# Per-part store semaphores for the three bf16 parts of K and Q in the projection phase

A Trainium2 kernel in raw Bass, reviewed for correctness before it was run.

## The reference

~~~python
import numpy as np
import jax
import jax.numpy as jnp
def _softmax(x, axis=-1):
    return jax.nn.softmax(x, axis=axis)
def _gelu(x):
    return jax.nn.gelu(x, approximate=True)
def _silu(x):
    return jax.nn.silu(x)
def _sigmoid(x):
    return jax.nn.sigmoid(x)
def _layernorm(x, axis=-1, eps=1e-05):
    m = jnp.mean(x, axis=axis, keepdims=True)
    v = jnp.var(x, axis=axis, keepdims=True)
    return (x - m) / jnp.sqrt(v + eps)
def _scatter_add(tgt, idx, src, axis=0):
    return tgt.at[idx].add(src)
def _segment_sum(src, seg, n):
    return jax.ops.segment_sum(src, seg, n)
kernel_name = 'mk_adaln_d1_jaxref_r4_19d30b'
def setup_inputs(seed: int=0):
    np.random.seed(seed)
    _w = jnp.asarray
    def _L0_attn_setup():
        import jax, jax.numpy as jnp
        import numpy as np
        import math
        N_HEAD = 16
        HEAD_QKV = 256
        WM_DECAY_LENGTH = 512
        WM_DECAY_RATE = 1.0
        WM_ECHOIC = 16
        def decay_weight_matrix(n):
            dl = WM_DECAY_LENGTH - WM_ECHOIC + 1
            nums = jnp.linspace(0.0, 1.0, dl)
            decay_values = 1.0 - jnp.power(nums, 1.0 / (np.e * WM_DECAY_RATE))
            decay_values = jnp.concatenate([jnp.ones(WM_ECHOIC - 1), decay_values])
            decay_values = decay_values[:n]
            idx = jnp.arange(n)[:, None] - jnp.arange(n)[None, :]
            mat = decay_values[jnp.clip(idx, 0, n - 1)]
            return jnp.tril(mat).astype(jnp.float32)
        key = jax.random.key(seed)
        k1, k2, k3 = jax.random.split(key, 3)
        B, T, C = (2, 512, 256)
        x = jax.random.normal(k1, (B, T, C), dtype=jnp.float32)
        W_attn = jax.random.normal(k2, (C, 3 * HEAD_QKV), dtype=jnp.float32) * (1.0 / math.sqrt(C))
        W_proj = jax.random.normal(k3, (HEAD_QKV, C), dtype=jnp.float32) * (1.0 / math.sqrt(HEAD_QKV))
        return {'x': x, 'W_attn': W_attn, 'W_proj': W_proj}
    _L0_attn_in = _L0_attn_setup()
    def _L0_ffn_setup():
        import jax, jax.numpy as jnp
        import numpy as np
        ALPHA = 1.0
        key = jax.random.key(seed)
        ks = jax.random.split(key, 7)
        B, S, IN, OUT = (8, 2048, 256, 256)
        RANK, DDIM, UDIM = (4, 100, 50)
        return {'hidden_states': jax.random.normal(ks[0], (B, S, IN), dtype=jnp.float32), 'W': jax.random.normal(ks[1], (OUT, IN), dtype=jnp.float32) * 0.02, 'b': jax.random.normal(ks[2], (OUT,), dtype=jnp.float32) * 0.02, 'lora_down': jax.random.normal(ks[3], (RANK, DDIM), dtype=jnp.float32) * 0.1, 'lora_up': jax.random.normal(ks[4], (UDIM, RANK), dtype=jnp.float32) * 0.1, 'down_aux': jax.random.normal(ks[5], (DDIM, IN), dtype=jnp.float32) * 0.03, 'up_aux': jax.random.normal(ks[6], (OUT, UDIM), dtype=jnp.float32) * 0.03}
    _L0_ffn_in = _L0_ffn_setup()
    _L0_c = _w((lambda *s: np.random.randn(*s).astype(np.float32) * 0.05)(1, 256))
    _L0_wmod = _w((lambda *s: np.random.randn(*s).astype(np.float32) * 0.05)(256, 6 * 256) * 256 ** (-0.5))
    _d = {'L0_attn_x': _L0_attn_in['x'], 'L0_attn_W_attn': _L0_attn_in['W_attn'], 'L0_attn_W_proj': _L0_attn_in['W_proj'], 'L0_ffn_W': _L0_ffn_in['W'], 'L0_ffn_b': _L0_ffn_in['b'], 'L0_ffn_lora_down': _L0_ffn_in['lora_down'], 'L0_ffn_lora_up': _L0_ffn_in['lora_up'], 'L0_ffn_down_aux': _L0_ffn_in['down_aux'], 'L0_ffn_up_aux': _L0_ffn_in['up_aux'], 'L0_c': _L0_c, 'L0_wmod': _L0_wmod}
    _x0 = _d['L0_attn_x']
    _d['L0_attn_x'] = jax.random.normal(jax.random.fold_in(jax.random.key(seed), 1), (1, 4096, 256), dtype=_x0.dtype)
    del _x0
    return _d
def reference(L0_attn_x, L0_attn_W_attn, L0_attn_W_proj, L0_ffn_W, L0_ffn_b, L0_ffn_lora_down, L0_ffn_lora_up, L0_ffn_down_aux, L0_ffn_up_aux, L0_c, L0_wmod):
    def _L0_attn_ref(x, W_attn, W_proj):
        import jax, jax.numpy as jnp
        import numpy as np
        import math
        N_HEAD = 16
        HEAD_QKV = 256
        WM_DECAY_LENGTH = 512
        WM_DECAY_RATE = 1.0
        WM_ECHOIC = 16
        def decay_weight_matrix(n):
            dl = WM_DECAY_LENGTH - WM_ECHOIC + 1
            nums = jnp.linspace(0.0, 1.0, dl)
            decay_values = 1.0 - jnp.power(nums, 1.0 / (np.e * WM_DECAY_RATE))
            decay_values = jnp.concatenate([jnp.ones(WM_ECHOIC - 1), decay_values])
            decay_values = decay_values[:n]
            idx = jnp.arange(n)[:, None] - jnp.arange(n)[None, :]
            mat = decay_values[jnp.clip(idx, 0, n - 1)]
            return jnp.tril(mat).astype(jnp.float32)
        B, T, C = x.shape
        hd = HEAD_QKV // N_HEAD
        qkv = x @ W_attn
        q, k, v = jnp.split(qkv, 3, axis=-1)
        q = q.reshape(B, T, N_HEAD, hd).transpose(0, 2, 1, 3)
        k = k.reshape(B, T, N_HEAD, hd).transpose(0, 2, 1, 3)
        v = v.reshape(B, T, N_HEAD, hd).transpose(0, 2, 1, 3)
        att = jnp.einsum('bhqd,bhkd->bhqk', q, k) * (1.0 / math.sqrt(hd))
        causal = jnp.tril(jnp.ones((T, T), dtype=bool))
        att = jnp.where(causal, att, -jnp.inf)
        att = jax.nn.softmax(att, axis=-1)
        att = att * decay_weight_matrix(T)
        y = jnp.einsum('bhqk,bhkd->bhqd', att, v)
        y = y.transpose(0, 2, 1, 3).reshape(B, T, HEAD_QKV)
        return y @ W_proj
    def _L0_ffn_ref(hidden_states, W, b, lora_down, lora_up, down_aux, up_aux):
        import jax, jax.numpy as jnp
        import numpy as np
        ALPHA = 1.0
        lilora_weight = up_aux @ (lora_up @ (lora_down @ down_aux))
        base = jnp.einsum('bsi,oi->bso', hidden_states, W) + b
        delta = jnp.einsum('bsi,oi->bso', hidden_states, lilora_weight)
        return base + ALPHA * delta
    x = L0_attn_x
    mod = (_silu(L0_c) @ L0_wmod).reshape(L0_c.shape[0], 6, 1, -1)
    sa, ca, ga, sb, cb, gb = (mod[:, 0], mod[:, 1], mod[:, 2], mod[:, 3], mod[:, 4], mod[:, 5])
    ga = (2 * (ga >= 0) - 1) * jnp.maximum(jnp.abs(ga), 0.25)
    gb = (2 * (gb >= 0) - 1) * jnp.maximum(jnp.abs(gb), 0.25)
    h = _layernorm(x, axis=-1) * (1 + ca) + sa
    x = x + ga * _L0_attn_ref(h, L0_attn_W_attn, L0_attn_W_proj)
    h = _layernorm(x, axis=-1) * (1 + cb) + sb
    x = x + gb * _L0_ffn_ref(h, L0_ffn_W, L0_ffn_b, L0_ffn_lora_down, L0_ffn_lora_up, L0_ffn_down_aux, L0_ffn_up_aux)
    return x
_drawn_inputs = setup_inputs
def setup_inputs(seed=0):
    import zlib
    import numpy as np
    out = dict(_drawn_inputs(seed))
    spreads = {}
    factors = {'L0_attn_W_attn': 4.512,
     'L0_attn_W_proj': 4.462,
     'L0_ffn_b': 200.0,
     'L0_ffn_lora_down': 8.0,
     'L0_ffn_lora_up': 8.0,
     'L0_ffn_down_aux': 8.0,
     'L0_ffn_up_aux': 8.0,
     'L0_ffn_W': 8.0}
    for name, (base, spread) in spreads.items():
        noise = np.random.default_rng([zlib.crc32(name.encode()), seed]).standard_normal(out[name].shape)
        drawn = base * np.exp(spread * noise) if base else spread * noise
        out[name] = jnp.asarray(drawn.astype(out[name].dtype))
    for name, factor in factors.items():
        out[name] = (out[name] * factor).astype(out[name].dtype)
    return out
~~~

## The kernel before

This version passed the check below.

Parts that the change does not touch are left out, as marked.

~~~python
import concourse.bass as bass
from concourse import mybir
from contextlib import ExitStack
def kernel_body(nc, x, w_attn, w_proj, ffn_wT, ffn_b, lora_downT, lora_upT, down_aux, up_auxT,
                            cond_cols, w_mod, ident_in, causal_in, decay_cols, out):
    fp32 = mybir.dt.float32
    bf16 = mybir.dt.bfloat16
    ALU = mybir.AluOpType
    ACT = mybir.ActivationFunctionType
    AX_X = mybir.AxisListType.X
    P = 128
    T, C = x.shape
    CH = C // P
    NT = T // P
    NH, HD = 16, 16
    PARTS = 3
    PAIRS = [(0, 0), (0, 1), (0, 2), (1, 0), (1, 1), (2, 0)]
    SROWS = len(PAIRS) * HD
    G = 4
    GT = G * P
    NG = NT // G
    EPS = 1e-5
    BANK = 512
    CW = 2 * BANK
    RING = 3
    WIN = 5
    VR = 8
    SCORE_SCALE = -0.25
    SUM_LIMIT = 1e37
    def chunks(i):
        return -(-(i + 1) * P // CW)
    def chunk_keys(i, c):
        n = (i + 1) * P
        return max(0, n - CW * (c + 1)), n - CW * c
    def blocks(i):
        return min(WIN, i + 1)
    def jobs(i):
        nb = blocks(i)
        return [(0, min(3, nb))] + ([(3, nb)] if nb > 3 else [])
    NCMAX = chunks(NT - 1)
    first_multi = min(i for i in range(NT) if chunks(i) > 1)
    chunk_base = [0]
    for i in range(NT):
        chunk_base.append(chunk_base[-1] + NH * chunks(i))
    older_base = [0]
    for i in range(NT):
        older_base.append(older_base[-1] + NH * (chunks(i) - 1))
    jobs_base = [0]
    for i in range(NT):
        jobs_base.append(jobs_base[-1] + len(jobs(i)) * NH)
    class Unit:
        def __init__(self, i, q, s):
            self.i, self.q, self.s = i, q, s
            self.h = q * 3 + s
            self.nc = chunks(i)
            self.buf = (i * NH + s) % RING
            self.jobs = jobs(i)
        def chunk(self, c):
            return self.h * self.nc + (chunk_base[self.i] + c)
        def units(self):
            return self.h + self.i * NH
        def older(self, c):
            return self.h * (self.nc - 1) + (older_base[self.i] + c - 1)
        def place(self, c):
            if self.nc <= 2:
                return (self.i * NH + self.s - c) % RING
            return 0 if c == 0 else 1 + (c - 1) % 2
        def place_free(self, c):
            prev = self.back(1)
            if self.nc == 1:
                n = self.chunk(0) - (RING - 1)
                return None if isinstance(n, int) and n <= 0 else n
            if self.nc == 2:
                return prev.chunk(0) + c
            if c == 0:
                return prev.chunk(0) + 1
            if c <= 2:
                last = max(range(1, prev.nc), key=lambda k: (prev.nc > 2 and k % 2 == c % 2, k))
                return prev.chunk(last) + 1
            return self.chunk(c - 2) + 1
        def slot(self):
            return (self.s - 1) % 3
        def groups_before_reuse(self):
            if isinstance(self.h, int) and self.h < 2:
                return self.i * GROUPS
            return self.q + (self.i * GROUPS + 1 + (self.s - 1) // 3)
        def groups_issued(self):
            if isinstance(self.h, int) and self.h < 2:
                return self.i * GROUPS + self.h
            return self.q + (self.i * GROUPS + (self.s + 2) // 3)
        def all_jobs(self):
            return self.h * len(self.jobs) + jobs_base[self.i]
        def back(self, lag):
            if isinstance(self.q, int):
                h = self.h - lag
                i = self.i
                if h < 0:
                    h, i = h + NH, i - 1
                return Unit(i, h // 3, h % 3) if i >= 0 else None
            s = self.s - lag
            return Unit(self.i, self.q + s // 3, s % 3)
    PEEL = 4
    def tile_units(eng, i, body):
        for h in range(PEEL):
            body(Unit(i, h // 3, h % 3), h)
        with eng.Fori(0, (NH - PEEL) // 3) as k:
            for r in range(3):
                s = PEEL + r
                body(Unit(i, k + s // 3, s % 3), None)
    TLAG = 2
    GROUPS = 1 + (NH - 1) // 3
    def paired(eng, n, body):
        for g in (0, 1):
            body(g, g, 0, g, n - 1 - g)
        with eng.Fori(1, n // 2 - 1) as k:
            for b in range(2):
                body(k * 2 + b, b, k, 2, 2)
        for g in (n - 2, n - 1):
            body(g, g % 2, g // 2, 2, n - 1 - g)
    parts_d = nc.dram_tensor("parts_d", [PARTS, 2, C, T], bf16, kind="Internal").ap()
    v_d = nc.dram_tensor("v_d", [T, C], fp32, kind="Internal").ap()
    y_d = nc.dram_tensor("y_d", [T, C], fp32, kind="Internal").ap()
    x_tiles = x.rearrange("(t p) c -> p t c", p=P)
    v_tiles = v_d.rearrange("(t p) c -> p t c", p=P)
    y_tiles = y_d.rearrange("(t p) c -> p t c", p=P)
    out_tiles = out.rearrange("(t p) c -> p t c", p=P)
    ctx = ExitStack()
    with ctx:
        def sb(name, shape, dt, scope=ctx):
            return scope.enter_context(nc.sbuf_tensor(name, shape, dt))
        def sem(name):
            return ctx.enter_context(nc.semaphore(name))
        k_stack = sb("k_stack", [SROWS, NH, T], bf16)
        ident = sb("ident", [P, P], fp32)
        ident_b = sb("ident_b", [P, P], bf16)
        causal = sb("causal", [P, P], bf16)
        wp_g = sb("wp_g", [P, CH, C], fp32)
        wf_g = sb("wf_g", [P, CH, C], fp32)
        f_bias = sb("f_bias", [P, C], fp32)
        eps_t = sb("eps_t", [P, 1], fp32)
        cond_loaded = sem("cond_loaded")
        wm_loaded = sem("wm_loaded")
        wa_loaded = sem("wa_loaded")
        aux_loaded = sem("aux_loaded")
        x_loaded = [sem(f"x_loaded{b}") for b in range(2)]
        v_step = sem("v_step")
        a_step = sem("a_step")
        pe_step = sem("pe_step")
        stat6_done = sem("stat6_done")
        stats_ready = sem("stats_ready")
        std_ready = sem("std_ready")
        rstd_done = sem("rstd_done")
        xn_ready = sem("xn_ready")
        xnT_ready = sem("xnT_ready")
        hT_by_act = sem("hT_by_act")
        hT_by_dve = sem("hT_by_dve")
        kq_ready = sem("kq_ready")
        v_ready = sem("v_ready")
        kq_out = sem("kq_out")
        v_out = sem("v_out")
        high_ready = sem("high_ready")
        rest1_ready = sem("rest1_ready")
        mid_ready = sem("mid_ready")
        low_ready = sem("low_ready")
        parts_stored = [sem(f"parts_stored{b}") for b in range(2)]
        v_stored = [sem(f"v_stored{b}") for b in range(2)]
        k_loaded = sem("k_loaded")
        s1 = ExitStack()
        with s1:
            w0 = sb("w0", [P, 9 * CH * C], fp32, s1)
            wmod_t = w0[:, 0:6 * CH * C].rearrange("p (h n) -> p h n", h=CH)
            wa = w0[:, 6 * CH * C:].rearrange("p (h n) -> p h n", h=CH)
            wa_f = w0[:, 0:3 * CH * C].rearrange("p (h n) -> p h n", h=CH)
            hT_odd = w0[:, 3 * CH * C:3 * CH * C + CH * GT].rearrange("p (h t) -> p h t", h=CH)
            v_sb = w0[:, 6 * CH * C:6 * CH * C + G * C].rearrange("p (t c) -> p t c", t=G)
            ld_t = sb("ld_t", [100, 4], fp32, s1)
            lu_t = sb("lu_t", [4, 50], fp32, s1)
            da_t = sb("da_t", [100, C], fp32, s1)
            ua_t = sb("ua_t", [50, C], fp32, s1)
            b_row = sb("b_row", [1, C], fp32, s1)
            ones_t = sb("ones_t", [P, P], fp32, s1)
            cnd = sb("cnd", [P, CH], fp32, s1)
            sil = sb("sil", [P, CH], fp32, s1)
            tmp_c = sb("tmp_c", [P, CH], fp32, s1)
            kq32 = sb("kq32", [P, 2, 4, GT], fp32, s1)
            sil_bc = kq32[:, 0, 0, 0:CH * P].rearrange("p (h n) -> p h n", h=CH)
            sh_a = kq32[:, 0, 1, 0:CH * P].rearrange("p (h n) -> p h n", h=CH)
            mod_c = sb("mod_c", [P, 4, CH], fp32, s1)
            gates = sb("gates", [P, 2, C], fp32, s1)
            kq_bias = sb("kq_bias", [P, 4], fp32, s1)
            v_bias = sb("v_bias", [P, C], fp32, s1)
            a2_t = sb("a2_t", [4, C], fp32, s1)
            a3_t = sb("a3_t", [50, C], fp32, s1)
            xs = sb("xs", [P, 2, G, C], fp32, s1)
            sh_b = xs[:, 0, 0, :].rearrange("p (h n) -> p h n", h=CH)
            gsign = xs[:, 0, 2:4, :]
            xn = sb("xn", [P, G, C], fp32, s1)
            st6 = sb("st6", [P, 2, G, 6], fp32, s1)
            mv = sb("mv", [P, 2, G, 2], fp32, s1)
            sd = sb("sd", [P, 2, G], fp32, s1)
            rsd = sb("rsd", [P, 2, G], fp32, s1)
            hT = [sb("hT", [P, CH, GT], fp32, s1)[:], hT_odd]
            part = [sb(f"part{n}", [P, 4, GT], bf16, s1) for n in range(PARTS)]
            pt_ps = s1.enter_context(nc.psum_tensor("pt_ps", [P, CH, GT], fp32))
            kq_ps = s1.enter_context(nc.psum_tensor("kq_ps", [P, 4, GT], fp32))
            v_ps = s1.enter_context(nc.psum_tensor("v_ps", [P, G, C], fp32))
            w_ps = kq_ps
            KQ_OFF = [C, C + P, 0, P]
            SHIFT_A, SCALE_A, SHIFT_B, SCALE_B = range(4)
            MOD_OF = [0, 1, 3, 4]
            wa_d = w_attn.rearrange("(h p) n -> p h n", p=P)
            PE_MOD, PE_GATES, PE_BIAS, PE_A2, PE_A3, PE_LW, PE_FB = range(1, 8)
            V_EPS, V_SIL, V_SH, V_BIAS, V_A2, V_A3, V_WF = 2, 7, 10, 20, 21, 22, 30
            block = s1.enter_context(nc.Block())
            @block.sync
            def _(sp):
                sp.dma_start(cnd[:], cond_cols).then_inc(cond_loaded, 16)
                sp.dma_start(wmod_t, w_mod.rearrange("(h p) n -> p h n", p=P)).then_inc(wm_loaded, 16)
                def load_x(g, b):
                    sp.dma_start(xs[:, b], x_tiles[:, bass.ds(g * G, G), :]).then_inc(x_loaded[b], 16)
                load_x(0, 0)
                for dst, src in ((ident[:], ident_in), (wa, wa_d)):
                    sp.dma_start(dst, src).then_inc(wa_loaded, 16)
                load_x(1, 1)
                for dst, src in ((wp_g[:], w_proj.rearrange("(h p) n -> p h n", p=P)),
                                 (wf_g[:], ffn_wT.rearrange("(h p) n -> p h n", p=P)),
                                 (ld_t[:], lora_downT), (lu_t[:], lora_upT), (da_t[:], down_aux),
                                 (ua_t[:], up_auxT), (b_row[:], ffn_b), (causal[:], causal_in)):
                    sp.dma_start(dst, src).then_inc(aux_loaded, 16)
                sp.wait_ge(xn_ready, 1)
                load_x(2, 0)
                def body(g, b, k, first, last):
                    tok = bass.ds(g * GT, GT)
                    if g + 3 < NG:
                        sp.wait_ge(xn_ready, g + 2)
                        load_x(g + 3, 1 - b)
                    for n, ready in ((0, high_ready), (None, v_out), (1, mid_ready), (2, low_ready)):
                        sp.wait_ge(ready, g + 1)
                        if n is None:
                            sp.dma_start(v_tiles[:, bass.ds(g * G, G), :], v_sb).then_inc(v_stored[b], 16)
                            continue
                        for kq in range(2):
                            sp.dma_start(parts_d[n, kq].rearrange("(m p) t -> p m t", p=P)[:, :, tok],
                                         part[n][:, 2 * kq:2 * kq + 2, :]).then_inc(parts_stored[b], 16)
                    sp.wait_ge(parts_stored[b], (k + 1) * 96)
                    for j, (_, kp) in enumerate(PAIRS):
                        sp.dma_start(k_stack[HD * j:HD * (j + 1), :, tok],
                                     parts_d[kp, 0, :, tok].rearrange("(h d) t -> d h t", d=HD)).then_inc(k_loaded, 16)
                for g in range(NG):
                    body(g, g % 2, g // 2, min(g, 2), min(NG - 1 - g, 2))
                sp.wait_ge(k_loaded, 16 * len(PAIRS) * NG)
                for b in range(2):
                    sp.wait_ge(v_stored[b], 16 * (NG // 2))
            @block.scalar
            def _(act):
                act.wait_ge(cond_loaded, 16)
                nc.scalar.activation(tmp_c[:], cnd[:], ACT.Exp, scale=-1.0).then_inc(a_step, 1)
                act.wait_ge(v_step, V_EPS)
                def std(g, b):
                    act.wait_ge(stats_ready, g + 1)
                    nc.scalar.activation(sd[:, b, :], mv[:, b, :, 1], ACT.Sqrt, bias=eps_t[:, 0:1]).then_inc(std_ready, 1)
                def half_hT(g, b):
                    act.wait_ge(xnT_ready, g + 1)
                    nc.scalar.copy(hT[b][:, 0, :], pt_ps[:, 0, :]).then_inc(hT_by_act, 1)
                std(0, 0)
                half_hT(0, 0)
                std(1, 1)
                def body(g, b, k, first, last):
                    if first >= 2:
                        act.wait_ge(low_ready, g - 1)
                    elif first == 0:
                        act.wait_ge(v_step, V_BIAS)
                    for m in range(4):
                        act.wait_ge(kq_ready, g * 4 + (m + 1))
                        nc.scalar.activation(kq32[:, b, m, :], kq_ps[:, m, :], ACT.Identity, bias=kq_bias[:, m:m + 1]
                                             ).then_inc(kq_out, 1)
                    if last >= 1:
                        if first >= 1:
                            act.wait_ge(v_ready, g)
                        half_hT(g + 1, 1 - b)
                    if first >= 1:
                        act.wait_ge(parts_stored[1 - b], (k + b) * 96)
                    act.wait_ge(kq_out, g * 4 + 4)
                    nc.scalar.copy(part[0][:], kq32[:, b]).then_inc(high_ready, 1)
                    if last >= 2:
                        std(g + 2, b)
                    act.wait_ge(rest1_ready, g + 1)
                    nc.scalar.copy(part[1][:], kq32[:, b]).then_inc(mid_ready, 1)
                paired(act, NG, body)
            @block.gpsimd
            def _(pool):
                def body(g, b, k, first, last):
                    pool.wait_ge(mid_ready, g + 1)
                    nc.gpsimd.tensor_tensor(part[2][:], kq32[:, b], part[1][:], ALU.subtract).then_inc(low_ready, 1)
                paired(pool, NG, body)
            steps = [0]
            @block.vector
            def _(dve):
                def step(ins):
                    steps[0] += 1
                    ins.then_inc(v_step, 1)
                    return steps[0]
                def serial(ins):
                    dve.wait_ge(v_step, step(ins))
                step(nc.vector.memset(ones_t[:], 1.0))
                serial(nc.vector.memset(eps_t[:], EPS))
                assert steps[0] == V_EPS
                dve.wait_ge(a_step, 1)
                serial(nc.vector.tensor_scalar_add(tmp_c[:], tmp_c[:], 1.0))
                serial(nc.vector.reciprocal(tmp_c[:], tmp_c[:]))
                serial(nc.vector.tensor_tensor(sil[:], cnd[:], tmp_c[:], ALU.mult))
                for cc in range(CH):
                    n = step(nc.vector.tensor_scalar(sil_bc[:, cc, :], ones_t[:], sil[:, cc:cc + 1], None, ALU.mult))
                assert n == V_SIL
                def stats(g, b, k):
                    dve.wait_ge(x_loaded[b], (k + 1) * 16)
                    for t in range(G):
                        last = nc.vector.bn_stats(st6[:, b, t, :], xs[:, b, t, :])
                    last.then_inc(stat6_done, 1)
                def means(g, b):
                    for t in range(G):
                        last = nc.vector.bn_aggr(mv[:, b, t, :], st6[:, b, t, :])
                    last.then_inc(stats_ready, 1)
                def normalise(g, b):
                    dve.wait_ge(std_ready, g + 1)
                    nc.vector.reciprocal(rsd[:, b, :], sd[:, b, :]).then_inc(rstd_done, 1)
                    dve.wait_ge(rstd_done, g + 1)
                    for t in range(G):
                        last = nc.vector.tensor_scalar(xn[:, t, :], xs[:, b, t, :], mv[:, b, t, 0:1],
                                                       rsd[:, b, t:t + 1], ALU.subtract, ALU.mult)
                    last.then_inc(xn_ready, 1)
                def half_hT(g, b):
                    dve.wait_ge(xnT_ready, g + 1)
                    nc.vector.tensor_copy(hT[b][:, 1, :], pt_ps[:, 1, :]).then_inc(hT_by_dve, 1)
                stats(0, 0, 0)
                dve.wait_ge(stat6_done, 1)
                means(0, 0)
                dve.wait_ge(stats_ready, 1)
                normalise(0, 0)
                dve.wait_ge(pe_step, PE_MOD)
                serial(nc.vector.tensor_copy(mod_c[:], w_ps[:, 2, 0:8].rearrange("p (v h) -> p v h", h=CH)))
                for cc in range(CH):
                    n = step(nc.vector.tensor_scalar(sh_a[:, cc, :], ones_t[:], mod_c[:, SHIFT_A, cc:cc + 1], None, ALU.mult))
                assert n == V_SH
                for v in (SCALE_A, SCALE_B):
                    serial(nc.vector.tensor_scalar_add(mod_c[:, v, :], mod_c[:, v, :], 1.0))
                dve.wait_ge(pe_step, PE_GATES)
                step(nc.vector.tensor_copy(gates[:].rearrange("p a c -> p (a c)"), w_ps[:, 0, :]))
                dve.wait_ge(wa_loaded, 32)
                for cc in range(CH):
                    step(nc.vector.tensor_scalar(wa_f[:, cc, 0:C], wa[:, cc, 0:C], mod_c[:, SCALE_A, cc:cc + 1],
                                                 SCORE_SCALE, ALU.mult, ALU.mult))
                    step(nc.vector.tensor_scalar(wa_f[:, cc, C:3 * C], wa[:, cc, C:3 * C],
                                                 mod_c[:, SCALE_A, cc:cc + 1], None, ALU.mult))
                half_hT(0, 0)
                stats(1, 1, 0)
                dve.wait_ge(stat6_done, 2)
                means(1, 1)
                dve.wait_ge(pe_step, PE_BIAS)
                step(nc.vector.tensor_copy(kq_bias[:, 0:2], w_ps[:, 2, 0:2]))
                step(nc.vector.tensor_scalar(kq_bias[:, 2:4], w_ps[:, 2, 2:4], SCORE_SCALE, None, ALU.mult))
                serial(nc.vector.tensor_copy(v_bias[:], w_ps[:, 1, 0:C]))
                assert steps[0] == V_BIAS
                def body(g, b, k, first, last):
                    if last >= 1:
                        dve.wait_ge(xnT_ready, g + 1)
                        dve.wait_ge(stats_ready, g + 2)
                        normalise(g + 1, 1 - b)
                    if last >= 2:
                        stats(g + 2, b, k + 1)
                    if last >= 1:
                        if first >= 1:
                            dve.wait_ge(v_ready, g)
                        if last >= 2:
                            dve.wait_ge(stat6_done, g + 3)
                        half_hT(g + 1, 1 - b)
                    if last >= 2:
                        means(g + 2, b)
                    dve.wait_ge(high_ready, g + 1)
                    nc.vector.tensor_tensor(kq32[:, b], kq32[:, b], part[0][:], ALU.subtract).then_inc(rest1_ready, 1)
                    dve.wait_ge(v_ready, g + 1)
                    if first >= 1:
                        dve.wait_ge(v_stored[1 - b], (k + b) * 16)
                    nc.vector.tensor_tensor(v_sb, v_ps[:], v_bias[:].unsqueeze(1).to_broadcast([P, G, C]),
                                            ALU.add).then_inc(v_out, 1)
                paired(dve, NG, body)
                dve.wait_ge(pe_step, PE_A2)
                assert step(nc.vector.tensor_copy(a2_t[:], w_ps[0:4, 3, 0:C])) == V_A2
                dve.wait_ge(pe_step, PE_A3)
                assert step(nc.vector.tensor_copy(a3_t[:], w_ps[0:50, 3, 0:C])) == V_A3
                g2 = gates[:].rearrange("p a c -> p (a c)")
                s2 = gsign.rearrange("p a c -> p (a c)")
                serial(nc.vector.tensor_scalar(s2, g2, 0.0, 2.0, ALU.is_ge, ALU.mult))
                serial(nc.vector.tensor_scalar_add(s2, s2, -1.0))
                serial(nc.vector.tensor_tensor(g2, g2, s2, ALU.mult))
                serial(nc.vector.scalar_tensor_tensor(g2, g2, 0.25, s2, ALU.max, ALU.mult))
                for cc in range(CH):
                    step(nc.vector.tensor_scalar(sh_b[:, cc, :], ones_t[:], mod_c[:, SHIFT_B, cc:cc + 1], None, ALU.mult))
                dve.wait_ge(pe_step, PE_LW)
                for cc in range(CH):
                    serial(nc.vector.tensor_tensor(wf_g[:, cc, :], wf_g[:, cc, :], w_ps[:, 3, C * cc:C * (cc + 1)], ALU.add))
                assert steps[0] == V_WF
                dve.wait_ge(pe_step, PE_FB)
                for cc in range(CH):
                    step(nc.vector.tensor_tensor(wp_g[:, cc, :], wp_g[:, cc, :], gates[:, 0, :], ALU.mult))
                    step(nc.vector.scalar_tensor_tensor(wf_g[:, cc, :], wf_g[:, cc, :], mod_c[:, SCALE_B, cc:cc + 1],
                                                        gates[:, 1, :], ALU.mult, ALU.mult))
                step(nc.vector.tensor_tensor(f_bias[:], w_ps[:, 0, 0:C], gates[:, 1, :], ALU.mult))
                serial(nc.vector.tensor_copy(ident_b[:], ident[:]))
            @block.tensor
            def _(pe):
                def transposes(g):
                    pe.wait_ge(xn_ready, g + 1)
                    for t in range(G):
                        for cc in range(CH):
                            last = nc.tensor.transpose(pt_ps[:, cc, P * t:P * (t + 1)], xn[:, t, P * cc:P * (cc + 1)], ident[:])
                    last.then_inc(xnT_ready, 1)
                pe.wait_ge(wm_loaded, 16)
                pe.wait_ge(v_step, V_SIL)
                for a, v in enumerate(MOD_OF):
                    for hf in range(CH):
                        for cc in range(CH):
                            last = nc.tensor.matmul(w_ps[:, 2, 2 * a + hf:2 * a + hf + 1],
                                                    wmod_t[:, cc, C * v + P * hf:C * v + P * (hf + 1)],
                                                    sil[:, cc:cc + 1], start=(cc == 0), stop=(cc == CH - 1))
                last.then_inc(pe_step, 1)
                for a, v in ((0, 2), (1, 5)):
                    for cc in range(CH):
                        last = nc.tensor.matmul(w_ps[:, 0, C * a:C * (a + 1)], sil_bc[:, cc, :],
                                                wmod_t[:, cc, C * v:C * (v + 1)], start=(cc == 0), stop=(cc == CH - 1))
                last.then_inc(pe_step, 1)
                pe.wait_ge(wa_loaded, 32)
                transposes(0)
                pe.wait_ge(v_step, V_SH)
                for m in range(4):
                    for cc in range(CH):
                        nc.tensor.matmul(w_ps[:, 2, m:m + 1], wa[:, cc, KQ_OFF[m]:KQ_OFF[m] + P],
                                         mod_c[:, SHIFT_A, cc:cc + 1], start=(cc == 0), stop=(cc == CH - 1))
                for cc in range(CH):
                    last = nc.tensor.matmul(w_ps[:, 1, 0:C], sh_a[:, cc, :], wa[:, cc, 2 * C:3 * C],
                                            start=(cc == 0), stop=(cc == CH - 1))
                last.then_inc(pe_step, 1)
                pe.wait_ge(v_step, V_BIAS)
                def body(g, b, k, first, last):
                    pe.wait_ge(hT_by_act, g + 1)
                    pe.wait_ge(hT_by_dve, g + 1)
                    for m in range(4):
                        if first >= 1:
                            pe.wait_ge(kq_out, g * 4 + (m - 3))
                        for cc in range(CH):
                            mm = nc.tensor.matmul(kq_ps[:, m, :], wa_f[:, cc, KQ_OFF[m]:KQ_OFF[m] + P], hT[b][:, cc, :],
                                                  start=(cc == 0), stop=(cc == CH - 1))
                        mm.then_inc(kq_ready, 1)
                    if last >= 1:
                        transposes(g + 1)
                    if first >= 1:
                        pe.wait_ge(v_out, g)
                    for t in range(G):
                        for cc in range(CH):
                            mm = nc.tensor.matmul(v_ps[:, t, :], hT[b][:, cc, P * t:P * (t + 1)], wa_f[:, cc, 2 * C:3 * C],
                                                  start=(cc == 0), stop=(cc == CH - 1))
                    mm.then_inc(v_ready, 1)
                paired(pe, NG, body)
                pe.wait_ge(kq_out, 4 * NG)
                pe.wait_ge(aux_loaded, 128)
                nc.tensor.matmul(w_ps[0:4, 3, 0:C], ld_t[:], da_t[:], start=True, stop=True).then_inc(pe_step, 1)
                pe.wait_ge(v_step, V_A2)
                nc.tensor.matmul(w_ps[0:50, 3, 0:C], lu_t[:], a2_t[:], start=True, stop=True).then_inc(pe_step, 1)
                pe.wait_ge(v_step, V_A3)
# ... lines 470 to 478 left out
        def attention(full):
# ... lines 480 to 502 left out
            with s2:
# ... lines 504 to 510 left out
                TC = 32
# ... lines 512 to 523 left out
                s_ps = s2.enter_context(nc.psum_tensor(tag + "s_ps", [P, RING, CW], fp32))
                t_ps = s2.enter_context(nc.psum_tensor(tag + "t_ps", [P, 2, BANK], fp32))
# ... lines 526 to 613 left out
                def _(pe):
                    def body(u, peeled):
# ... lines 616 to 628 left out
                        SPLIT = 2
# ... lines 630 to 660 left out
                @block.scalar
                def _(act):
                    def exponential(u, c):
                        k0, k1 = chunk_keys(u.i, c)
                        b = u.place(c)
                        if full:
                            act.wait_ge(max_ready, u.chunk(c) + 1)
                        elif c == 0:
                            act.wait_ge(max_ready, u.units() + 1)
                        else:
                            act.wait_ge(older_ready, u.older(c) + 1)
                        par = u.i % 2
                        cm = c if full else 0
                        dst = src = s_ps[:, b, 0:k1 - k0]
                        if c == 0:
                            old = u.back(RING)
                            if old is not None:
                                act.wait_ge(job_ready, old.all_jobs() + len(old.jobs))
                            dst = probs[:, u.buf, 0:k1 - k0]
                        nc.scalar.activation(dst, src, ACT.Exp, bias=negmax[:, par, u.h, cm:cm + 1], scale=-1.0,
                                             accum_out=sums[:, par, u.h, c:c + 1]).then_inc(exp_done, 1)
                    def weights(i):
                        act.wait_ge(spread_ready, i + 1 - first_multi)
                        n = chunks(i)
                        nc.scalar.activation(weight[:, :, 0:n], spread[:, :, 0:n], ACT.Exp).then_inc(weight_ready, 1)
# ... lines 686 to 690 left out
                    for i in range(NT):
                        tile_units(act, i, body)
                    if full:
                        weights(NT - 1)
                @block.gpsimd
                def _(pool):
                    nc.gpsimd.memset(vstage0[:], 0.0).then_inc(zeroed, 1)
                    nc.gpsimd.memset(vstage[:], 0.0).then_inc(zeroed, 1)
                    pool.wait_ge(zeroed, 2)
                    def stage(i, q, heads):
                        nb = blocks(i)
# ... lines 702 to 711 left out
                    def last_group(i):
                        pool.wait_ge(group_done, GROUPS * i + GROUPS - 1)
                        stage(i, GROUPS - 2, 3)
                    def body(u, peeled):
                        if peeled == 0 and u.i > 0:
                            last_group(u.i - 1)
                        if peeled == 1:
                            if u.i % 2 == 0:
                                pool.wait_ge(vals_loaded[(u.i // 2) % 2], 16 * (u.i // 4 + 1))
                            stage(u.i, 0, 1)
                        if peeled is None and u.s == 1:
                            k = u.q - 1
                            pool.wait_ge(group_done, k + (GROUPS * u.i + 1))
                            stage(u.i, k, 3)
                    for i in range(NT):
                        tile_units(pool, i, body)
                    last_group(NT - 1)
                tsteps = [0]
# ... lines 730 to 851 left out
        NB = NT // B3
# ... lines 853 to 870 left out
        with s3:
# ... lines 872 to 883 left out
            yT_ps = s3.enter_context(nc.psum_tensor("yT_ps", [P, 2, B3, CH, P], fp32))
            at_ps = s3.enter_context(nc.psum_tensor("at_ps", [P, 2, B3, C], fp32))
            nT_ps = s3.enter_context(nc.psum_tensor("nT_ps", [P, 2, B3, CH, P], fp32))
            ff_ps = s3.enter_context(nc.psum_tensor("ff_ps", [P, 2, B3, C], fp32))
            block = s3.enter_context(nc.Block())
            DEPTH = 3
            HEAD = DEPTH + 1
# ... lines 891 to 969 left out
            @block.scalar
            def _(act):
                def copy_y(batch):
                    m, b, _, _ = batch
                    act.wait_ge(yT_ready, m + 1)
                    if reused(batch):
                        act.wait_ge(att_ready, m - 1)
                    nc.scalar.copy(yT[:, b], yT_ps[:, b]).then_inc(yT_out, 1)
                def deviation(batch):
                    m, b, _, _ = batch
                    act.wait_ge(var_ready, m + 1)
                    if reused(batch):
                        act.wait_ge(inv_done, m - 1)
                    nc.scalar.activation(sd3[:, b, :], mv3[:, b, :, 1], ACT.Sqrt, bias=eps_t[:, 0:1]).then_inc(dev_ready, 1)
                def copy_n(batch):
                    m, b, _, _ = batch
                    act.wait_ge(nT_ready, m + 1)
                    if reused(batch):
                        act.wait_ge(ff_ready, m - 1)
                    nc.scalar.copy(nT[:, b], nT_ps[:, b]).then_inc(nT_out, 1)
                def body(at):
                    for work, lag in ((copy_y, 0), (deviation, 1), (copy_n, 2)):
                        if at(lag) is not None:
                            work(at(lag))
                pipeline(act, body)
            @block.gpsimd
            def _(pool):
                def add_bias(batch):
                    m, b, _, _ = batch
                    pool.wait_ge(x2_done, m + 1)
                    if reused(batch):
                        pool.wait_ge(o_ready, m - 1)
                    nc.gpsimd.tensor_tensor(x2b[:, b], x2[:, b], f_bias[:].unsqueeze(1).to_broadcast([P, B3, C]),
                                            ALU.add).then_inc(biased, 1)
                def body(at):
                    if at(1) is not None:
                        add_bias(at(1))
                pipeline(pool, body)
            @block.vector
            def _(dve):
# ... lines 1010 to 1050 left out
def kernel(**inputs):
# ... lines 1052 to 1057 left out
    P, WIN, LENGTH, ECHOIC = 128, 5, 512, 16
# ... lines 1059 to 1077 left out
    for name, v in ins.items():
        v = _np.ascontiguousarray(v)
        arrays[f"{name}_dram"] = v
        args.append(nc.dram_tensor(f"{name}_dram", v.shape, _mybir.dt.from_np(v.dtype), kind="ExternalInput").ap())
    out = nc.dram_tensor("out_dram", ins["x"].shape, _mybir.dt.float32, kind="ExternalOutput").ap()
# ... lines 1083 to 1086 left out
~~~

## The change

The projection phase splits K and Q into high, mid and low bf16 parts and stores each to DRAM. One semaphore pair used to count all six stores of a token group, so the scalar engine could not start the next group's high part until the low part of the previous group had landed. The change gives each part its own pair of store semaphores and makes each writer wait only for the stores of the buffer it is about to overwrite. The sync engine waits for all three before it reads the parts back into `k_stack`.

~~~diff
--- before.py
+++ after.py
@@ -161,9 +161,9 @@
         high_ready = sem("high_ready")
         rest1_ready = sem("rest1_ready")
         mid_ready = sem("mid_ready")
         low_ready = sem("low_ready")
-        parts_stored = [sem(f"parts_stored{b}") for b in range(2)]
+        part_stored = [[sem(f"{name}_stored{b}") for b in range(2)] for name in ("high", "mid", "low")]
         v_stored = [sem(f"v_stored{b}") for b in range(2)]
         k_loaded = sem("k_loaded")
         s1 = ExitStack()
         with s1:
@@ -240,10 +240,11 @@
                             sp.dma_start(v_tiles[:, bass.ds(g * G, G), :], v_sb).then_inc(v_stored[b], 16)
                             continue
                         for kq in range(2):
                             sp.dma_start(parts_d[n, kq].rearrange("(m p) t -> p m t", p=P)[:, :, tok],
-                                         part[n][:, 2 * kq:2 * kq + 2, :]).then_inc(parts_stored[b], 16)
-                    sp.wait_ge(parts_stored[b], (k + 1) * 96)
+                                         part[n][:, 2 * kq:2 * kq + 2, :]).then_inc(part_stored[n][b], 16)
+                    for n in range(PARTS):
+                        sp.wait_ge(part_stored[n][b], (k + 1) * 32)
                     for j, (_, kp) in enumerate(PAIRS):
                         sp.dma_start(k_stack[HD * j:HD * (j + 1), :, tok],
                                      parts_d[kp, 0, :, tok].rearrange("(h d) t -> d h t", d=HD)).then_inc(k_loaded, 16)
                 for g in range(NG):
@@ -278,20 +279,24 @@
                         if first >= 1:
                             act.wait_ge(v_ready, g)
                         half_hT(g + 1, 1 - b)
                     if first >= 1:
-                        act.wait_ge(parts_stored[1 - b], (k + b) * 96)
+                        act.wait_ge(part_stored[0][1 - b], (k + b) * 32)
                     act.wait_ge(kq_out, g * 4 + 4)
                     nc.scalar.copy(part[0][:], kq32[:, b]).then_inc(high_ready, 1)
                     if last >= 2:
                         std(g + 2, b)
                     act.wait_ge(rest1_ready, g + 1)
+                    if first >= 1:
+                        act.wait_ge(part_stored[1][1 - b], (k + b) * 32)
                     nc.scalar.copy(part[1][:], kq32[:, b]).then_inc(mid_ready, 1)
                 paired(act, NG, body)
             @block.gpsimd
             def _(pool):
                 def body(g, b, k, first, last):
                     pool.wait_ge(mid_ready, g + 1)
+                    if first >= 1:
+                        pool.wait_ge(part_stored[2][1 - b], (k + b) * 32)
                     nc.gpsimd.tensor_tensor(part[2][:], kq32[:, b], part[1][:], ALU.subtract).then_inc(low_ready, 1)
                 paired(pool, NG, body)
             steps = [0]
             @block.vector
~~~

## The check

The check is the build for the chip, then a run in the instruction-level simulator with its race detector on. The run must end, and the outputs must be finite and agree with the reference within bounds. The ways it can end:

A. it passes
B. a data race: two accesses to the same memory (SBUF, PSUM or DRAM) that nothing orders, a PSUM bank conflict among them
C. a semaphore race: a wait that different increments can meet, or an increment or clear that is not ordered with a wait and can change what the wait sees
D. deadlock or hang: instructions wait on each other for ever, whether the build finds the cycle, the simulator stops, or the run times out
E. NaN or inf turns up in an output or on the way
F. wrong values: finite, but they differ from the reference by more than the check allows
G. a read of memory that was never written or still holds another tile's data, or an access out of bounds
H. the build refuses the kernel: no space, an operand or instruction that the hardware rules do not allow, or a check of the builder such as low-precision accumulation
I. the chip stops the program with an error

## The review, before the run

The old wait `act.wait_ge(parts_stored[1 - b], (k + b) * 96)` did two jobs. It guarded the DMA reads of all three `part` buffers. Because the low store is issued only after `low_ready`, it also ordered the scalar engine behind the previous group's GpSimd work. Each lost edge has to be found again elsewhere.

**Counts.** There are two stores per part and group, so 32 per group on `part_stored[n][b]`.
- For b=1, group g-1 has the same k, and the wait is (k+1)*32. For b=0, group g-1 has index k-1, and the wait is k*32. Both are right.
- SP waits (k+1)*32 on all three before the `k_stack` loads, so the DRAM read-back is ordered.
- SP drains a semaphore before group g+2 increments it again, so no wait can be met by a mixture of groups.

**Deadlock.** Every new wait on ACT and GpSimd concerns stores of group g-1. SP issues those without needing anything from any engine's body g. No cycle.

**`part[0]`.** Written by ACT, read by the high store and by DVE's `rest1` subtract.
- The store is covered by `part_stored[0]`.
- DVE's read for g-1 is covered because ACT already passed `act.wait_ge(rest1_ready, g + 1)` in the previous body. Safe.

**`part[2]`.** Written by GpSimd, read only by its store. The new pool wait covers it. Safe.

**`kq32`.** GpSimd's read for g-2 is covered by `act.wait_ge(low_ready, g - 1)` before the bank is rewritten at g. Safe.

**`part[1]`: least trust.** It has two readers. One is the mid store, now covered by `part_stored[1][1 - b]`. The other is GpSimd: `nc.gpsimd.tensor_tensor(part[2][:], kq32[:, b], part[1][:], ALU.subtract)`, which signals `low_ready`. ACT's rewrite at group g, `nc.scalar.copy(part[1][:], kq32[:, b])`, needs `low_ready >= g`. Every path into that copy:
- ACT's own `low_ready` wait is g-1, one group short, and applies only when `first >= 2`. At g=1 there is none.
- `part_stored[1]` for g-1 comes from DMAs that SP issues before it waits for that group's `low_ready`.
- `part_stored[0]` is earlier still.
- `rest1_ready >= g+1` comes from DVE. Its newest direct wait on SP's DMAs before that point is, while `last >= 2`, `x_loaded` for group g+2, issued at the start of SP body g-1. That implies only `low_ready >= g-1`. DVE's `v_stored` wait for g-1 comes after `rest1`, and the v store precedes the low wait anyway.
- `kq_ready` and `v_ready` lead through PE to ACT and DVE, and bring no `low_ready` newer than g-1.

With numbers at g=1: ACT needs `part_stored[0][0] >= 32`, `rest1_ready >= 2` and `part_stored[1][0] >= 32`. All can hold while GpSimd is still subtracting with group 0's `part[1]`, since `low_ready` may still be 0. At g=2 ACT requires `low_ready >= 1`, but 2 is needed. The same gap recurs through g=7. The new pool wait can delay GpSimd's read further.

The old code closed this: 96 on `parts_stored` includes the low stores, which SP issues after `low_ready`. This is a write-after-read pair on SBUF with no ordering between two engines. The Trainium skill's "Trainium Architecture — The Big Picture" says engines synchronise only through semaphores.

**Would values go wrong?** The subtract covers 2048 elements per partition, about 4.5 µs by the skill's "GPSIMD Engine Reference". ACT has four activations, the high copy and a DVE subtract to get through first, so typical timing may give correct numbers. An ordering-based detector reports the pair regardless.

**Others.** There are four more semaphores, with distinct names. Shapes, dtypes, PSUM use and numerics are unchanged. `hT`, `pt_ps`, `kq_ps`, `v_sb` and `xs` have their own waits and did not lean on `parts_stored`. The repair is `act.wait_ge(low_ready, g)` before the `part[1]` copy.

Chances: A 9%, B 86%, C 1%, D 1%, E 0.5%, F 1%, G 0.5%, H 0.5%, I 0.5%.

Forecast: B

## The result

The version failed with a data race.

~~~text
RaceCondition: Single-core race (core 0)
WRITE(part1) without proper synchronization with prior op READ(part1) which is Pool instruction #6, but this WRITE is only synchronized with Pool instructions through #4.
Prior Instruction I-409 :  PL TensorTensor wait:S[mid_ready]>=1 out=[dt.bfloat16@part2_set:[[2048, 128], [1, 2048]]] in=[dt.float32@kq32_set:[[4096, 128], [1, 2048]], dt.bfloat16@part1_set:[[2048, 128], [1, 2048]]] op=AluOpType.subtract  update:S[low_ready]++1
Current Instruction I-287 : ACT TensorCopy wait:S[mid_stored0]>=32 out=[dt.bfloat16@part1_set:[[2048, 128], [1, 2048]]] in=[dt.float32@kq32_set+2048:[[4096, 128], [1, 2048]]]  update:S[mid_ready]++1
~~~

## The repair

A later version passed the same check. Against the failing version:

~~~diff
--- before.py
+++ after.py
@@ -282,18 +282,19 @@
                     if first >= 1:
                         act.wait_ge(part_stored[0][1 - b], (k + b) * 32)
                     act.wait_ge(kq_out, g * 4 + 4)
                     nc.scalar.copy(part[0][:], kq32[:, b]).then_inc(high_ready, 1)
                     if last >= 2:
                         std(g + 2, b)
                     act.wait_ge(rest1_ready, g + 1)
                     if first >= 1:
                         act.wait_ge(part_stored[1][1 - b], (k + b) * 32)
+                        act.wait_ge(low_ready, g)
                     nc.scalar.copy(part[1][:], kq32[:, b]).then_inc(mid_ready, 1)
                 paired(act, NG, body)
             @block.gpsimd
             def _(pool):
                 def body(g, b, k, first, last):
                     pool.wait_ge(mid_ready, g + 1)
                     if first >= 1:
                         pool.wait_ge(part_stored[2][1 - b], (k + b) * 32)
                     nc.gpsimd.tensor_tensor(part[2][:], kq32[:, b], part[1][:], ALU.subtract).then_inc(low_ready, 1)
~~~

## Why

The fault is a missing order between two engines on `part[1]`.

`part[1]` is one buffer with no double-buffering, and ACT rewrites it every token group: `nc.scalar.copy(part[1][:], kq32[:, b]).then_inc(mid_ready, 1)`. It has two readers. One is the pair of mid stores issued by SP. The other is GpSimd: `nc.gpsimd.tensor_tensor(part[2][:], kq32[:, b], part[1][:], ALU.subtract).then_inc(low_ready, 1)`. The rewrite at group g has to follow both reads of group g-1.

Before the change, one line covered both: `act.wait_ge(parts_stored[1 - b], (k + b) * 96)`. The 96 counts six stores, the two low ones among them. SP issues the low stores only after `low_ready`, and `low_ready` is raised by the GpSimd subtract. The wait therefore implied that GpSimd had finished, although it names only stores.

After the change ACT waits for `part_stored[0]` and `part_stored[1]`. Both count stores that SP issues before it waits for that group's `low_ready`. ACT's only direct wait on GpSimd is `act.wait_ge(low_ready, g - 1)`, under `first >= 2`. It is one group short, and at g=1 it does not run. `rest1_ready` comes from DVE and carries no newer word from GpSimd.

The tool's two instructions can be counted out.
- I-409 waits for `mid_ready>=1` and reads `kq32` at offset 0. That is group 0, where `mid_ready, g + 1` equals 1.
- I-287 waits for `mid_stored0>=32` and reads `kq32` at +2048, so b=1. From `(k + b) * 32` equal to 32 it follows that k=0, which is group 1.

So group 1's write to `part[1]` is not ordered after group 0's subtract. By the code the same gap holds at every later group up to g=7 (NG is 8). The message shows only this first pair.

The repair adds one line under `if first >= 1:`: `act.wait_ge(low_ready, g)`. The subtract of group g-1 raises `low_ready` to g when it completes, so the copy can no longer start before that read has ended. This cures the fault, because it is the missing edge itself.

It adds no cycle. The awaited subtract needs `mid_ready` at g and, from g=2 on, the low stores of group g-2, and nothing of any engine's body g. The repaired version passed.

The repair is also narrower than the old 96. It stands just before the `part[1]` copy, so the same group's high copy is issued ahead of it, and it waits for the subtract of group g-1 and not for that group's low stores to land.

None of the change's new waits is wrong in what it counts; the fault is the order on GpSimd that went with the old wait. The `part_stored[1]` wait is still needed for the mid stores. The GpSimd wait on `part_stored[2]` guards `part[2]`. The `part_stored[0]` wait and SP's three waits count correctly, and all of them stand unchanged in the version that passed.

Waiting on ACT for `part_stored[2][1 - b]` to reach `(k + b) * 32` should also restore the order, at the price of waiting for the low stores (not run).

The evidence does not settle what the tool's Pool numbers 4 and 6 count, or whether the failing version would have given wrong values had the run gone on.

## On a chip

The hazard is real on a chip: by the code nothing makes ACT wait for that subtract, and the Trainium skill's "Trainium Architecture — The Big Picture" calls unsynced concurrent access to the same memory a real hazard. If GpSimd ran late, part of the low part would be computed from the next group's mid part, giving finite wrong scores. No run shows whether the timing ever comes to that, and ACT's and DVE's work in between should make it unlikely.

## The review in hindsight

The review was right in letter, buffer, engines and first trip. The deciding step was to list the readers of each part buffer instead of matching each store semaphore to its buffer: "It has two readers. One is the mid store", the other GpSimd. It then followed the waits that lead to the copy and found that they guarantee `low_ready` up to g-1 at most. Its case at g=1 is the pair in the tool message, and its proposed line is the one the repair added.

One remark needs a limit: "The new pool wait can delay GpSimd's read further." For the pair it worked out, group 0's subtract, that wait does not run, since it sits under `if first >= 1`. The remark applies only to later groups.

The estimate that timing would usually hide the fault rests on skill figures and was not run. It rightly did not move the forecast.

## What to carry to other kernels

When one combined wait is split into finer ones, write down every order the old wait implied, including those that reached it through another engine's wait before a DMA was issued. For each buffer that is rewritten, list all readers, compute engines as well as stores, and find the wait that covers each one for the previous trip that used the buffer. A wait on the same semaphore that is one trip short of that, or skipped on a trip that has such a previous one, does not cover it.
